# A change to a kernel

A Trainium2 kernel in raw Bass. Each change is traced through the code before it is run; then its result is given, and at the end why.

## The inputs

From the reference program:

~~~python
kernel_name = 'mk_flamingo_gated_d2_seqx_r4_2f59e6'
~~~

The reference program's inputs, by name, type and shape:

~~~text
x: float32 [8, 256, 1024]
ctx_4096: float32 [8, 256, 1024]
g_xattn: float32 [2]
g_ffn: float32 [2]
L0_ffn_g_codes: int32 [2752, 1024]
L0_ffn_g_absmax: float32 [2752, 16]
L0_ffn_g_lora_a: float32 [1024, 16]
L0_ffn_g_lora_b: float32 [16, 2752]
L0_ffn_u_codes: int32 [2752, 1024]
L0_ffn_u_absmax: float32 [2752, 16]
L0_ffn_u_lora_a: float32 [1024, 16]
L0_ffn_u_lora_b: float32 [16, 2752]
L0_ffn_d_codes: int32 [1024, 2752]
L0_ffn_d_absmax: float32 [1024, 43]
L0_ffn_d_lora_a: float32 [2752, 16]
L0_ffn_d_lora_b: float32 [16, 1024]
L1_ffn_W: float32 [1024, 1024]
L1_ffn_lora_A: float32 [32, 1024]
L1_ffn_lora_B: float32 [1024, 32]
L1_ffn_magnitude: float32 [1024]
~~~

## The kernel

This version passes the check below. Parts that the changes do not touch are left out, as marked.

~~~python
from contextlib import ExitStack
import numpy as np
import concourse.bass as bass
# ... lines 4 to 11 stand in the diff
P = 128
B, L, D = 8, 256, 1024
TILES = B * L // P
KD = D // P
BANK = 512
EPS = 1e-5
DFF, R0 = 2752, 16
PAIR = 2 * P
PAIRS = -(-DFF // PAIR)
DFF_PAD = PAIRS * PAIR
QBLK = 64
HEADS0 = 8
ROWS0 = L // HEADS0
TOPK = int(2 * np.log(L))
R1 = 32
HALVES = 2
UNITS = 12
TB = B * L // BANK
# ... lines 30 to 35 stand in the diff
       0.7229568362236023, 1.0]
def nf4_lines():
    out = []
    for j in (4, 5, 6, 7, 0, 1, 2, 3):
        s = NF4[2 * j + 1] - NF4[2 * j]
        o = NF4[2 * j] - 2 * j * s
        out.append((s, o) if j >= 4 else (-s, -o))
    return out
def pack_units():
    units = [(m, c, hf) for c in range(2) for m in (0, 1) for hf in range(2)]
    return units + [(2, c, hf) for c in range(2) for hf in range(2)]
FIRST = 1
def settler(passed):
# ... lines 49 to 59 stand in the diff
            return [ctx.enter_context(nc.sbuf_tensor(f"{name}{h}", shape, dt)) for h in range(2)]
        def sem1(name):
            return ctx.enter_context(nc.semaphore(name))
        def sem(name):
            return [sem1(f"{name}{h}") for h in range(2)]
        c_in, eq, ek = sb("c_in", [P, D]), sb("eq", [P, D]), sb("ek", [P, D])
        ekT, cT, rS = sb("ekT", [P, D]), sb("cT", [P, D]), sb("rS", [P, D])
        kvm = sb("kvm", [P, P])
        st, mv, ve, rstd, nmr = sb("st", [P, 12]), sb("mv", [P, 2]), sb("ve", [P, 1]), sb("rstd", [P, 1]), sb("nmr", [P, 1])
        st2, mv2, ve2, rstd2, nmr2 = sb("st2", [P, 12]), sb("mv2", [P, 2]), sb("ve2", [P, 1]), sb("rstd2", [P, 1]), sb("nmr2", [P, 1])
        cm, ncm, ksum, rks = sb("cm", [P, 1]), sb("ncm", [P, 1]), sb("ksum", [P, 1]), sb("rks", [P, 1])
# ... lines 71 to 82 stand in the diff
        stats2_done, mv2_done, ve2_done, rstd2_done, nmr2_done = (sem1(n) for n in ("stats2_done", "mv2_done", "ve2_done", "rstd2_done", "nmr2_done"))
        xn_done, hi_done = sem1("xn_done"), sem1("hi_done")
# ... lines 85 to 103 stand in the diff
                        for h in range(2):
                            pool.wait_ge(mvd, 2 * b + h + 1)
                            settle(pool)
                            pool.tensor_scalar(ve_[h][:], mv_[h][:, 1:2], EPS, None, ALU.add).then_inc(ved, 1)
                            pool.wait_ge(ved, 2 * b + h + 1)
# ... lines 109 to 116 stand in the diff
                        act.wait_ge(out_mm[h], b + FIRST)
                        settle(act)
                        act.activation(eq[h][:], X[:, b * 2 + h, :], ACT.Exp, scale=rstd[h][:], bias=nmr[h][:]).then_inc(eq_done, 1)
                        act.wait_ge(ekT_mm[h], b + FIRST)
                        act.wait_ge(rks_done[h], b + FIRST)
                        act.wait_ge(ncm_done, 2 * b + h + 1)
                        act.activation(ek[h][:], c_in[h][:], ACT.Exp, bias=ncm[h][:], accum_out=ksum[h][:]).then_inc(ek_done, 1)
                    for h in range(2):
                        act.wait_ge(kv_mm[h], b + FIRST)
                        act.wait_ge(cT_mm, 2 * b + h + 1)
                        act.activation(cT[h][:], psT[h][:], ACT.Copy).then_inc(cT_done, 1)
                    for h in range(2):
                        act.wait_ge(xnT_mm[h], b + FIRST)
                        act.wait_ge(nmr2_done, 2 * b + h + 1)
                        settle(act)
                        act.activation(xn[h][:], X[:, b * 2 + h, :], ACT.Identity, scale=rstd2[h][:], bias=nmr2[h][:]).then_inc(xn_done, 1)
# ... lines 133 to 144 stand in the diff
                        pe.wait_ge(ctx_in[h], b * 16 + 16)
                        for k in range(KD):
                            mm = pe.transpose(psT[h][:, k * P:(k + 1) * P], c_in[h][:, k * P:(k + 1) * P], ident[:])
                        mm.then_inc(cT_mm, 1)
                    for h in range(2):
                        pe.wait_ge(t1_done[h], b + FIRST)
                        pe.wait_ge(eq_done, 2 * b + h + 1)
                        for n in range(2):
                            mm = pe.matmul(psS[h][:, n * BANK:(n + 1) * BANK], blk[:], eq[h][:, n * BANK:(n + 1) * BANK], start=True, stop=True)
                        mm.then_inc(sums_done, 1)
                    for h in range(2):
# ... lines 156 to 159 left out
                        mm.then_inc(ekT_mm[h], 1)
                    for h in range(2):
# ... lines 162 to 164 left out
                        mm.then_inc(kv_mm[h], 1)
                    for h in range(2):
# ... lines 167 to 170 left out
                        mm.then_inc(out_mm[h], 1)
                    for h in range(2):
# ... lines 173 to 175 left out
                        mm.then_inc(xnT_mm[h], 1)
            @block.vector
            def _(dve):
                for used in (*rks_done, *lo_done, *t1_done):
                    dve.sem_inc(used, FIRST)
                def stats(b, h, st_, mv_, sd, md):
                    settle(dve)
                    for n in range(2):
                        dve.bn_stats(st_[h][:, 6 * n:6 * n + 6], X[:, b * 2 + h, n * BANK:(n + 1) * BANK]).then_inc(sd, 1)
                    dve.wait_ge(sd, 4 * b + 2 * h + 2)
                    settle(dve)
                    dve.bn_aggr(mv_[h][:], st_[h][:]).then_inc(md, 1)
# ... lines 188 to 194 stand in the diff
                        stats(b, h, st, mv, stats_done, mv_done)
                        dve.wait_ge(ctx_in[h], b * 16 + 16)
                        dve.reduce_max(cm[h][:], c_in[h][:], AX.X).then_inc(cmax_done, 1)
                        dve.wait_ge(cmax_done, 2 * b + h + 1)
                        dve.tensor_scalar(ncm[h][:], cm[h][:], -1.0, None, ALU.mult).then_inc(ncm_done, 1)
                        offset(b, h, mv, rstd, nmr, rstd_done, nmr_done)
                    for h in range(2):
                        dve.wait_ge(ek_done, 2 * b + h + 1)
                        dve.reciprocal(rks[h][:], ksum[h][:]).then_inc(rks_done[h], 1)
                        dve.wait_ge(ekT_mm[h], b + 1 + FIRST)
                        dve.tensor_copy(ekT[h][:], psT[h][:]).then_inc(ekT_done, 1)
                    for h in range(2):
                        dve.wait_ge(sums_done, 2 * b + h + 1)
                        dve.reciprocal(rS[h][:], psS[h][:]).then_inc(rS_done, 1)
                        dve.wait_ge(rks_done[h], b + 1 + FIRST)
                        dve.wait_ge(kv_mm[h], b + 1 + FIRST)
                        dve.scalar_tensor_tensor(kvm[h][:], psT[h][:, 0:P], rks[h][:], blk[:], ALU.mult, ALU.mult).then_inc(kvm_done, 1)
                    for h in range(2):
                        dve.wait_ge(rS_done, 2 * b + h + 1)
                        dve.wait_ge(out_mm[h], b + 1 + FIRST)
                        dve.tensor_tensor(rS[h][:], psS[h][:], rS[h][:], ALU.mult).then_inc(t1_done[h], 1)
                        dve.wait_ge(t1_done[h], b + 1 + FIRST)
                        dve.scalar_tensor_tensor(X[:, b * 2 + h, :], rS[h][:], tg[:, 0:1], X[:, b * 2 + h, :], ALU.mult, ALU.add).then_inc(x_done, 1)
                        dve.wait_ge(x_done, 2 * b + h + 1)
                        stats(b, h, st2, mv2, stats2_done, mv2_done)
# ... lines 220 to 229 stand in the diff
    OPS = 7
    RING = 3
    with ExitStack() as ctx:
        def sb(name, shape, dt=F32):
            return ctx.enter_context(nc.sbuf_tensor(name, shape, dt))
        def sem(name):
            return ctx.enter_context(nc.semaphore(name))
        codes = [sb(f"codes{s}", [P, BANK], I32) for s in range(RING)]
        absm = [sb(f"absm{s}", [P, BANK]) for s in range(RING)]
        line_all = sb("lines", [P, NL, BANK])
        line = [line_all[:, j, :] for j in range(NL)]
        wt = [sb(f"wt{s}", [P, BANK]) for s in range(2)]
# ... lines 242 to 247 left out
        rel = [sb(f"rel{s}", [P, BANK]) for s in range(2)]
        LROWS = 96
        lora_a = sb("lora_a", [LROWS, 3, D], HALF)
        lora_bf = sb("lora_bf", [LROWS, 3, PAIR])
        lora_b = sb("lora_b", [LROWS, 3, PAIR], HALF)
        la_f = line_all[0:LROWS, 0:6, :].rearrange("p (m t) n -> p m (t n)", m=3)
        ps_lora = [ctx.enter_context(nc.psum_tensor(f"ps_lora{s}", [P, BANK], F32)) for s in range(2)]
        ps_ring = [ctx.enter_context(nc.psum_tensor(f"ps_ring{s}", [P, BANK], F32)) for s in range(6)]
        codes_in = [sem(f"codes_in{s}") for s in range(RING)]
        absm_in = [sem(f"absm_in{s}") for s in range(RING)]
        la_in, la_hi, la_done = sem("la_in"), sem("la_hi"), sem("la_done")
        lb_in, lb_hi, lb_done = sem("lb_in"), sem("lb_hi"), sem("lb_done")
        line_done, line_used = sem("line_done"), sem("line_used")
        scaled, wt_done, whi_done, wlo_done = sem("scaled"), sem("wt_done"), sem("whi_done"), sem("wlo_done")
        lora_mm = sem("lora_mm")
        up_mm, rel_done, mul_done, hidhi_done, hidlo_done = (sem(n) for n in ("up_mm", "rel_done", "mul_done", "hidhi_done", "hidlo_done"))
        down_mm, acc_done = sem("down_mm"), sem("acc_done")
# ... lines 265 to 272 left out
        with nc.Block() as block:
            @block.sync
            def _(sp):
                sp.dma_start(la_f, io["lora_a"]).then_inc(la_in, 16)
                def load(j, u, first=False):
                    g = unit_no(j, u)
                    s = u % RING
                    if not first:
                        sp.wait_ge(scaled, g - RING + 1)
                    sp.dma_start(codes[s][:], io["codes"][j, u]).then_inc(codes_in[s], 16)
                    for half in range(2):
                        sp.dma_start(absm[s][half * QBLK:(half + 1) * QBLK, :],
                                     io["absmax"][j, u, half].partition_broadcast(QBLK)).then_inc(absm_in[s], 16)
                def load_lora(j, first=False):
                    if not first:
                        sp.wait_ge(lora_mm, j * UNITS)
                    sp.dma_start(lora_bf[:], io["lora_b"][j]).then_inc(lb_in, 16)
                load_lora(0, first=True)
                for u in range(UNITS):
                    load(0, u, first=u < RING)
                with sp.Fori(1, PAIRS) as j:
                    load_lora(j)
                    for u in range(UNITS):
                        load(j, u)
            @block.scalar
# ... lines 298 to 304 stand in the diff
                    for k, (slope, off) in enumerate(lines_of):
                        if not first:
                            act.wait_ge(line_used, (g - 1) * OPS + (OPS if k in (0, 4) else k if k < 4 else k - 1))
                        act.activation(
                            line[k], codes[u % RING][:], ACT.Copy, bias=off, scale=slope).then_inc(line_done, 1)
                def w_hi(j, u):
                    g = unit_no(j, u)
                    act.wait_ge(wt_done, g + 1)
                    act.activation(dest(u, 0), wt[u % 2][:], ACT.Copy).then_inc(whi_done, 1)
                def relu(j, c, t):
                    n = j * 2 * TB + c * TB + t
                    act.wait_ge(up_mm, n + 1)
                    act.activation(rel[t % 2][:], ps_ring[2 * (t % 2)][:], ACT.Relu).then_inc(rel_done, 1)
                def h_hi(j, c, t):
                    n = j * 2 * TB + c * TB + t
# ... lines 320 to 326 stand in the diff
                    lines(0, u, first=u == 0)
                    if u:
                        w_hi(0, u - 1)
                def pair(j, more):
                    for c in range(2):
                        for t in range(TB):
# ... lines 333 to 343 left out
                            elif more:
                                w_hi(j + 1, t - 1)
                                lines(j + 1, t)
                    if more:
                        for s in range(4):
                            w_hi(j + 1, 3 + s)
                            lines(j + 1, 4 + s)
                with act.Fori(0, PAIRS - 1) as j:
                    pair(j, True)
                pair(PAIRS - 1, False)
            @block.vector
            def _(dve):
# ... lines 356 to 364 stand in the diff
                    for base in (0, 4):
                        for k in range(1, 4):
                            dve.wait_ge(line_done, g * NL + base + k + 1)
# ... lines 368 to 377 left out
                    dve.tensor_tensor(wt[u % 2][:], line[0], line[4], ALU.subtract).then_inc(line_used, 1)
                    n += 1
# ... lines 380 to 389 stand in the diff
                    dve.tensor_tensor(dest(u, 1), wt[u % 2][:], dest(u, 0), ALU.subtract).then_inc(wlo_done, 1)
# ... lines 391 to 397 stand in the diff
                    dve.tensor_tensor(hid_lo[c][:, t * BANK:(t + 1) * BANK], rel[t % 2][:], hid_hi[c][:, t * BANK:(t + 1) * BANK],
                                      ALU.subtract).then_inc(hidlo_done, 1)
                def accumulate(j, n):
# ... lines 401 to 409 stand in the diff
                    if u:
                        w_lo(0, u - 1)
                def pair(j, more):
# ... lines 413 to 428 left out
                    for s in range(4):
                        for n in range(8 * s, 8 * s + 8):
                            if n == 0:
                                dve.wait_ge(acc_done, j * 2 * TILES + FIRST)
# ... lines 433 to 440 left out
            def _(pe):
# ... lines 442 to 522 left out
def phase_autocorrelation(nc, io, res):
    settle = settler(res["passed"])
    X, ident, tg, mhalf = (res[k] for k in ("X", "ident", "tg", "mhalf"))
    CB = BANK
    CH = CB // P
    U = 4
    N = B * 2
    c_d = io["ctx"].rearrange("b (t p) n -> b p t n", p=P)
    with ExitStack() as ctx:
        def sb(name, shape, dt=F32):
            return ctx.enter_context(nc.sbuf_tensor(name, shape, dt))
        def sem(name):
            return ctx.enter_context(nc.semaphore("a_" + name))
        fwd, inv, last = sb("fwd", [P, 2, 3, 2, P]), sb("inv", [P, 5, L]), sb("last", [P, P])
        half_gate = sb("half_gate", [P, 1])
        c_in = [sb(f"a_ctx{s}", [P, 2, D]) for s in range(2)]
# ... lines 539 to 550 left out
        const_in, gate_done = sem("const_in"), sem("gate_done")
        ctx_in = [sem(f"ctx_in{s}") for s in range(2)]
# ... lines 553 to 557 left out
        wT_mm, wT_done, ws_mm, wprod_done, wprod_comb, out_mm, x_done = (sem(n) for n in ("wT_mm", "wT_done", "ws_mm", "wprod_done", "wprod_comb", "out_mm", "x_done"))
        with nc.Block() as block:
            @block.sync
            def _(sp):
                sp.dma_start(fwd[:], io["fwd"]).then_inc(const_in, 16)
                sp.dma_start(inv[:], io["inv"]).then_inc(const_in, 16)
                sp.dma_start(last[:], io["last"]).then_inc(const_in, 16)
                for s in range(2):
                    sp.dma_start(c_in[s][:], c_d[s]).then_inc(ctx_in[s], 16)
                sp.dma_start(res["w1"][:], io["w1"]).then_inc(res["w1_in"], 16)
                with sp.Fori(1, B // 2) as m:
                    for s in range(2):
                        sp.wait_ge(out_mm, 4 * m - 2 + 2 * s + FIRST)
                        sp.dma_start(c_in[s][:], c_d[2 * m + s]).then_inc(ctx_in[s], 16)
            @block.gpsimd
            def _(pool):
                def rstd_of(batch):
                    pool.wait_ge(mv_done, 2 * batch + 2)
                    settle(pool)
                    pool.tensor_scalar(ve[:], mv[:, :, 1], EPS, None, ALU.add).then_inc(ve_done, 1)
                    pool.wait_ge(ve_done, batch + 1)
                    pool.tensor_tensor(rstd[:], ve[:], mhalf[:].to_broadcast([P, 2]), ALU.pow).then_inc(rstd_done, 1)
                def corr_diff(n):
                    pool.wait_ge(prod_done, 4 * n + 4)
                    pool.tensor_tensor(t_ir[:], t_ir[:], t_ri[:], ALU.subtract).then_inc(prod_diff, 1)
                def out_comb(n):
                    for k, (a, b_, op) in enumerate(((e_ri, e_ir, ALU.subtract), (n_rr, n_ii, ALU.add), (n_ri, n_ir, ALU.subtract))):
                        pool.wait_ge(wprod_done, 8 * n + (4, 6, 8)[k] + FIRST)
                        pool.tensor_tensor(a[:], a[:], b_[:], op).then_inc(wprod_comb, 1)
                rstd_of(0)
                corr_diff(0)
                def units(m, more):
                    for r in range(U):
                        n = U * m + r
                        if r % 2 == 0 and (more or r == 0):
                            rstd_of(2 * m + r // 2 + 1)
                        if more or r < U - 1:
                            corr_diff(n + 1)
                        out_comb(n)
                with pool.Fori(0, N // U - 1) as m:
                    units(m, True)
                units(N // U - 1, False)
            @block.scalar
            def _(act):
# ... lines 602 to 624 left out
                def units(m, more):
# ... lines 626 to 639 left out
            def _(pe):
# ... lines 641 to 707 left out
                def units(m, more):
# ... lines 709 to 724 left out
            def _(dve):
# ... lines 726 to 790 left out
                def add(n, m, r):
                    cb = r % 2
                    dve.wait_ge(out_mm, n + 1 + FIRST)
                    for t in range(2):
                        dst = X[:, U * m + 2 * (r // 2) + t, cb * CB:(cb + 1) * CB]
# ... lines 796 to 802 left out
                def units(m, more):
# ... lines 804 to 818 left out
def phase_dora_linear(nc, io, res):
    settle = settler(res["passed"])
    X, ident, tg, mhalf, E, w_in, stored = (res[k] for k in ("X", "ident", "tg", "mhalf", "w1", "w1_in", "stored"))
    out_d = io["out"].rearrange("b (h p) n -> b h p n", p=P)
    with ExitStack() as ctx:
        def sb(name, shape, dt=F32):
            return ctx.enter_context(nc.sbuf_tensor("d_" + name, shape, dt))
        def sb2(name, shape, dt=F32):
            return [sb(f"{name}{h}", shape, dt) for h in range(2)]
        def sem(name):
            return ctx.enter_context(nc.semaphore("d_" + name))
# ... lines 830 to 841 stand in the diff
        lora_mm, E_done, norm_done, rnorm_done, scaled = (sem(n) for n in ("lora_mm", "E_done", "norm_done", "rnorm_done", "scaled"))
        wT_mm, whi_done, wlo_done, gain_done, row_mm, row_done = (sem(n) for n in ("wT_mm", "whi_done", "wlo_done", "gain_done", "row_mm", "row_done"))
        stats_done, mv_done, ve_done, rstd_done, nmr_done, xn_done, hi_done = (
            sem(n) for n in ("stats_done", "mv_done", "ve_done", "rstd_done", "nmr_done", "xn_done", "hi_done"))
        T_mm, lo_done, out_mm, prod_done, x_done = (sem2(n) for n in ("T_mm", "lo_done", "out_mm", "prod_done", "x_done"))
        def following(b, h, steps):
            return b + (h + steps) // 2, (h + steps) % 2
        with nc.Block() as block:
            @block.sync
            def _(sp):
                for dst, name in ((la, "lora1_a"), (lb, "lora1_b"), (mag, "mag")):
                    sp.dma_start(dst[:], io[name]).then_inc(small_in, 16)
                with sp.Fori(0, B) as b:
                    for h in range(2):
                        sp.wait_ge(x_done[h], 2 * b + 2)
                        sp.dma_start(out_d[b, h], X[:, 2 * b + h, :]).then_inc(stored, 16)
                sp.wait_ge(stored, 16 * TILES)
            @block.gpsimd
            def _(pool):
                def rstd_of(b, h):
                    pool.wait_ge(mv_done, 2 * b + h + 1)
                    settle(pool)
                    pool.tensor_scalar(ve[h][:], mv[h][:, 1:2], EPS, None, ALU.add).then_inc(ve_done, 1)
                    pool.wait_ge(ve_done, 2 * b + h + 1)
                    pool.tensor_tensor(rstd[h][:], ve[h][:], mhalf[:], ALU.pow).then_inc(rstd_done, 1)
                for h in range(2):
                    rstd_of(0, h)
                for o in range(KD):
                    pool.wait_ge(norm_done, o + 1)
                    pool.tensor_tensor(rnorm[:, o:o + 1], norm2[:, o:o + 1], mhalf[:], ALU.pow).then_inc(rnorm_done, 1)
                with pool.Fori(1, B) as b:
                    for h in range(2):
                        rstd_of(b, h)
            @block.scalar
            def _(act):
                def normed(b, h):
                    act.wait_ge(T_mm[h], b + FIRST)
                    act.wait_ge(nmr_done, 2 * b + h + 1)
                    settle(act)
                    act.activation(xn[h][:], X[:, 2 * b + h, :], ACT.Identity, scale=rstd[h][:], bias=nmr[h][:]).then_inc(xn_done, 1)
                def high(b, h):
                    act.wait_ge(out_mm[h], 2 * b + FIRST)
                    act.wait_ge(T_mm[h], b + 1 + FIRST)
                    act.activation(x_hi[h][:], psT[h][:], ACT.Copy, scale=LN_SCALE).then_inc(hi_done, 1)
                for h in range(2):
                    normed(0, h)
                for o in range(KD + 1):
                    if o < KD:
                        act.wait_ge(E_done, o + 1)
                        if o:
                            act.wait_ge(norm_done, o)
                        act.activation(sq[:], E[:, o, :], ACT.Square, accum_out=norm2[:, o:o + 1]).then_inc(norm_done, 1)
                    if o >= 1:
                        act.wait_ge(wT_mm, o)
                        act.activation(w_hi[:, :, (o - 1) * P:o * P], psT[(o - 1) % 2][:].rearrange("p (k t) -> p k t", k=KD),
                                       ACT.Copy, scale=W_SCALE).then_inc(whi_done, 1)
                def batch(b, more):
                    for h in range(2):
                        if more or h == 0:
                            high(*following(b, h, 1))
                        if more:
                            normed(*following(b, h, 2))
                high(0, 0)
                with act.Fori(0, B - 1) as b:
                    batch(b, True)
                batch(B - 1, False)
            @block.tensor
            def _(pe):
# ... lines 910 to 961 left out
            def _(dve):
# ... lines 963 to 976 left out
                def add(b, h):
# ... lines 978 to 990 left out
                for o in range(KD + 2):
# ... lines 992 to 997 left out
                    if o >= 2:
                        dve.wait_ge(whi_done, o - 1)
                        cols = slice((o - 2) * P, (o - 1) * P)
                        dve.scalar_tensor_tensor(w_lo[:, :, cols], psT[(o - 2) % 2][:].rearrange("p (k t) -> p k t", k=KD), W_SCALE,
                                                 w_hi[:, :, cols], ALU.mult, ALU.subtract).then_inc(wlo_done, 1)
# ... lines 1003 to 1013 left out
                with dve.Fori(0, B - 1) as b:
                    batch(b, True)
                batch(B - 1, False)
def build(nc, io):
    with ExitStack() as ctx:
        def sb(name, shape, dt=F32):
            return ctx.enter_context(nc.sbuf_tensor(name, shape, dt))
        res = {"X": sb("X", [P, TILES, D]), "ident": sb("ident", [P, P]), "blk": sb("blk", [P, P]),
# ... lines 1022 to 1027 stand in the diff
            phase_linear_attention(nc, io, res)
            phase_nf4_ffn(nc, io, res)
        res["w1"], res["w1_in"] = sb("w1", [P, KD, D]), ctx.enter_context(nc.semaphore("w1_in"))
        phase_autocorrelation(nc, io, res)
        phase_dora_linear(nc, io, res)
def layouts(inputs):
    a = {k: np.asarray(v) for k, v in inputs.items()}
    padf = DFF_PAD - DFF
    kk = KD // 2
# ... lines 1037 to 1046 stand in the diff
    for u, (m, c, hf) in enumerate(units):
        if m < 2:
            cc, ss = gate_up[m]
            codes[:, u] = cc[:, c, :, hf].transpose(0, 3, 2, 1).reshape(PAIRS, P, BANK)
            absmax[:, u] = ss[:, c, :, hf].transpose(0, 3, 2, 1).reshape(PAIRS, 2, BANK)
        else:
            codes[:, u] = dc[hf, :, :, c].transpose(1, 2, 0)
# ... lines 1054 to 1072 stand in the diff
        "x": a["x"], "ctx": a["ctx_4096"], "g_xattn": a["g_xattn"], "g_ffn": a["g_ffn"],
        "ident": np.eye(P, dtype=np.float32), "blk": np.kron(np.eye(P // ROWS0), np.ones((ROWS0, ROWS0))).astype(np.float32),
        "codes": codes, "absmax": absmax, "lora_a": lora_a, "lora_b": lora_b,
    }
    return {k: np.ascontiguousarray(v) for k, v in arrays.items()}
def kernel(**inputs):
# ... lines 1079 to 1081 left out
    arrays, io = {}, {}
    for name, arr in layouts(inputs).items():
        arrays[f"in_{name}"] = arr
        io[name] = nc.dram_tensor(f"in_{name}", arr.shape, mybir.dt.from_np(arr.dtype), kind="ExternalInput").ap()
    io["out"] = nc.dram_tensor("out_0", (B, L, D), F32, kind="ExternalOutput").ap()
# ... lines 1087 to 1089 left out
~~~

## The check

Each version is built for the chip and then run in the instruction-level simulator with its race detector on. The run must end, and the outputs must be finite and agree with the reference within bounds. A version can fail by a data race, a semaphore race, a deadlock, NaN or inf, wrong values, a read of memory that it has not written, or a refusal by the build. The simulator fills memory that was never written with NaN and refuses most reads of bytes that still belong to an earlier tile. The race detector takes semaphore waits and drains, with what follows from them, as order. Queue order serves between TensorE's matmuls and transposes, except in the row-tile case below; on another engine it does not order a compute instruction's write after an earlier compute instruction's read, whatever the distance. It also counts as data races, when nothing orders them, two engines on one PSUM bank and 32-partition quadrant, reads included; two matmuls from different row tiles of one tiling mode into one bank and quadrant; and two Pool instructions in which different Q7 cores both read or both write the same 16 partitions, the cores being counted from each operand's start partition. A wait on an engine's compute instruction covers its earlier compute instructions. Most reads of SBUF or PSUM bytes last written under another tensor's name are refused, padding included.

## Change 1, to the kernel above

~~~diff
--- before.py
+++ after.py
@@ -4,8 +4,7 @@
 from concourse import mybir
 F32 = mybir.dt.float32
 I32 = mybir.dt.int32
-HALF = mybir.dt.bfloat16
-FINE = mybir.dt.float16
+HALF = mybir.dt.float16
 ALU = mybir.AluOpType
 ACT = mybir.ActivationFunctionType
 AX = mybir.AxisListType
@@ -30,6 +29,7 @@
 BIG = 3.0e38
 W_SCALE = 2.0 ** 12
 LN_SCALE = 2.0 ** 6
+WMAX, ABMAX, HMAX = 2.0 ** 13, 2.0 ** 13, 2.0 ** 15
 NF4 = [-1.0, -0.6961928009986877, -0.5250730514526367, -0.39491748809814453, -0.28444138169288635,
        -0.18477343022823334, -0.09105003625154495, 0.0, 0.07958029955625534, 0.16093020141124725,
        0.2461123019456863, 0.33791524171829224, 0.44070982933044434, 0.5626170039176941,
@@ -49,11 +49,110 @@
     def settle(engine):
         engine.sem_inc(passed, 1)
     return settle
+def phase_prepare(nc, io, res):
+    X, ident, blk, tg, mhalf, gates, x_in = (res[k] for k in ("X", "ident", "blk", "tg", "mhalf", "gates", "x_in"))
+    x_d = io["x"].rearrange("b (h p) n -> b h p n", p=P)
+    NQ, NA, NB = io["bound_q"].shape[-1], KD, DFF_PAD // P
+    TINY = 1e-30
+    with ExitStack() as ctx:
+        def sb(name, shape, dt=F32):
+            return ctx.enter_context(nc.sbuf_tensor("p_" + name, shape, dt))
+        def sem(name):
+            return ctx.enter_context(nc.semaphore("p_" + name))
+        q, a, b = sb("q", [P, 3, NQ]), sb("a", [P, 3, NA, R0]), sb("b", [P, 3, NB, R0])
+        a_rows, b_cols = sb("a_rows", [P, 3, NA]), sb("b_cols", [P, 3, NB])
+        own, every, norms = sb("own", [P, 12]), sb("every", [P, 12]), sb("norms", [P, 12])
+        top, diag, ones, half = sb("top", [9, 1]), sb("diag", [9, 9]), sb("ones", [P, P]), sb("half", [P, 1])
+        M, N, rM, rN, ab, rab, abp, ratio, nn = (sb(n, [P, k]) for n, k in (
+            ("M", 3), ("N", 3), ("rM", 3), ("rN", 3), ("ab", 2), ("rab", 2), ("abp", 1), ("ratio", 3), ("nn", 1)))
+        ps_top = ctx.enter_context(nc.psum_tensor("ps_top", [9, P], F32))
+        ps_all = ctx.enter_context(nc.psum_tensor("ps_all", [P, 12], F32))
+        bound_in, const_in, gates_in, const_set = sem("bound_in"), sem("const_in"), sem("gates_in"), sem("const_set")
+        squared, step, top_mm, all_mm, norms_done, tanh_done = (sem(n) for n in ("squared", "step", "top_mm", "all_mm", "norms_done", "tanh_done"))
+        OWN, DIAG, EVERY = 6, 8, 9
+        with nc.Block() as block:
+            @block.sync
+            def _(sp):
+                for dst, name in ((q, "bound_q"), (a, "bound_a"), (b, "bound_b")):
+                    sp.dma_start(dst[:], io[name]).then_inc(bound_in, 16)
+                sp.dma_start(ident[:], io["ident"]).then_inc(const_in, 16)
+                sp.dma_start(blk[:], io["blk"]).then_inc(const_in, 16)
+                for n, g in enumerate(("g_xattn", "g_ffn")):
+                    sp.dma_start(gates[:, 2 * n:2 * n + 2], io[g].partition_broadcast(P)).then_inc(gates_in, 16)
+                with sp.Fori(0, B) as i:
+                    for h in range(2):
+                        sp.dma_start(X[:, i * 2 + h, :], x_d[i, h]).then_inc(x_in[h], 16)
+            @block.gpsimd
+            def _(pool):
+                pool.memset(mhalf[:], -0.5).then_inc(const_set, 1)
+                pool.memset(half[:], 0.5).then_inc(const_set, 1)
+                pool.memset(ones[:], 1.0).then_inc(const_set, 1)
+                pool.wait_ge(const_set, 3)
+                pool.wait_ge(step, EVERY)
+                pool.tensor_tensor(norms[:], every[:], half[:].to_broadcast([P, 12]), ALU.pow).then_inc(norms_done, 1)
+            @block.scalar
+            def _(act):
+                act.wait_ge(bound_in, 48)
+                for t in (q, a, b):
+                    act.activation(t[:], t[:], ACT.Square).then_inc(squared, 1)
+                act.wait_ge(gates_in, 32)
+                act.activation(tg[:], gates[:], ACT.Tanh).then_inc(tanh_done, 1)
+            @block.tensor
+            def _(pe):
+                pe.wait_ge(const_in, 32)
+                pe.wait_ge(step, OWN)
+                pe.matmul(ps_top[:], own[:, 0:9], ident[:], start=True, stop=True).then_inc(top_mm, 1)
+                pe.wait_ge(const_set, 3)
+                pe.matmul(ps_all[:, 9:12], ones[:], own[:, 9:12], start=True, stop=True)
+                pe.wait_ge(step, DIAG)
+                pe.matmul(ps_all[:, 0:9], ones[0:9, :], diag[:], start=True, stop=True).then_inc(all_mm, 1)
+            @block.vector
+            def _(dve):
+                dve.wait_ge(squared, 3)
+                dve.reduce_max(own[:, 0:3], q[:], AX.X).then_inc(step, 1)
+                dve.reduce_sum(a_rows[:], a[:], AX.X).then_inc(step, 1)
+                dve.reduce_sum(b_cols[:], b[:], AX.X).then_inc(step, 1)
+                dve.wait_ge(step, 3)
+                dve.reduce_max(own[:, 3:6], a_rows[:], AX.X).then_inc(step, 1)
+                dve.reduce_max(own[:, 6:9], b_cols[:], AX.X).then_inc(step, 1)
+                dve.reduce_sum(own[:, 9:12], a_rows[:], AX.X).then_inc(step, 1)
+                dve.wait_ge(top_mm, 1)
+                dve.reduce_max(top[:], ps_top[:], AX.X).then_inc(step, 1)
+                dve.wait_ge(step, 7)
+                dve.tensor_scalar(diag[:], ident[0:9, 0:9], top[:], None, ALU.mult).then_inc(step, 1)
+                dve.wait_ge(all_mm, 1)
+                dve.tensor_copy(every[:], ps_all[:]).then_inc(step, 1)
+                dve.wait_ge(norms_done, 1)
+                max_q, max_a, max_b, norm_a = (norms[:, 3 * k:3 * k + 3] for k in range(4))
+                dve.tensor_tensor(M[:], max_a, max_b, ALU.mult).then_inc(step, 1)
+                dve.tensor_tensor(N[:], norm_a, max_b, ALU.mult).then_inc(step, 1)
+                dve.reduce_max(ab[:], norms[:, 3:9].rearrange("p (s m) -> p s m", s=2), AX.X).then_inc(step, 1)
+                dve.wait_ge(step, 12)
+                dve.scalar_tensor_tensor(M[:], max_q, TINY, M[:], ALU.max, ALU.add).then_inc(step, 1)
+                dve.tensor_scalar(ratio[:], max_q, D ** 0.5, TINY, ALU.mult, ALU.max).then_inc(step, 1)
+                dve.tensor_scalar(ab[:], ab[:], TINY, None, ALU.max).then_inc(step, 1)
+                dve.wait_ge(step, 15)
+                dve.tensor_tensor(N[:], ratio[:], N[:], ALU.add).then_inc(step, 1)
+                dve.reciprocal(rM[:], M[:]).then_inc(step, 1)
+                dve.reciprocal(rab[:], ab[:]).then_inc(step, 1)
+                dve.tensor_tensor(abp[:], ab[:, 0:1], ab[:, 1:2], ALU.mult).then_inc(step, 1)
+                dve.wait_ge(step, 19)
+                dve.reciprocal(rN[:], N[:]).then_inc(step, 1)
+                dve.tensor_tensor(nn[:], N[:, 0:1], N[:, 1:2], ALU.mult).then_inc(step, 1)
+                dve.tensor_scalar(res["w_scale"][:], rM[:], WMAX, None, ALU.mult).then_inc(step, 1)
+                dve.tensor_scalar(res["ab_scale"][:], rab[:], ABMAX, None, ALU.mult).then_inc(step, 1)
+                dve.wait_ge(step, 23)
+                dve.tensor_scalar(res["lora_gain"][:], res["w_scale"][:], abp[:], ABMAX ** -2, ALU.mult, ALU.mult).then_inc(step, 1)
+                dve.tensor_tensor(ratio[:], M[:], rN[:], ALU.mult).then_inc(step, 1)
+                dve.scalar_tensor_tensor(nn[:], M[:, 2:3], D / (WMAX * HMAX), nn[:], ALU.mult, ALU.mult).then_inc(step, 1)
+                dve.wait_ge(step, 26)
+                dve.scalar_tensor_tensor(res["hid_gain"][:], ratio[:, 0:1], HMAX / (D * WMAX ** 2 * LN_SCALE ** 2), ratio[:, 1:2], ALU.mult, ALU.mult).then_inc(step, 1)
+                dve.wait_ge(tanh_done, 1)
+                dve.tensor_tensor(res["ffn_gain"][:], nn[:], tg[:, 2:3], ALU.mult).then_inc(step, 1)
+                dve.wait_ge(step, 28)
 def phase_linear_attention(nc, io, res):
     settle = settler(res["passed"])
-    X, xT_hi, xT_lo, ident, blk, tg, mhalf, gates = (
-        res[k] for k in ("X", "xT_hi", "xT_lo", "ident", "blk", "tg", "mhalf", "gates"))
-    x_d = io["x"].rearrange("b (h p) n -> b h p n", p=P)
+    X, xT_hi, xT_lo, ident, blk, tg, mhalf = (res[k] for k in ("X", "xT_hi", "xT_lo", "ident", "blk", "tg", "mhalf"))
     c_d = io["ctx"].rearrange("b (h p) n -> b h p n", p=P)
     with ExitStack() as ctx:
         def sb(name, shape, dt=F32):
@@ -71,12 +170,9 @@
         xn = sb("xn", [P, D])
         psS = [ctx.enter_context(nc.psum_tensor(f"psS{h}", [P, D], F32)) for h in range(2)]
         psT = [ctx.enter_context(nc.psum_tensor(f"psT{h}", [P, D], F32)) for h in range(2)]
-        const_in = ctx.enter_context(nc.semaphore("const_in"))
-        gates_in = ctx.enter_context(nc.semaphore("gates_in"))
-        mhalf_set = ctx.enter_context(nc.semaphore("mhalf_set"))
-        tanh_done = ctx.enter_context(nc.semaphore("tanh_done"))
-        x_in, ctx_in, rks_done, ekT_mm, kv_mm, out_mm, t1_done, xnT_mm, lo_done = (
-            sem(n) for n in ("x_in", "ctx_in", "rks_done", "ekT_mm", "kv_mm", "out_mm", "t1_done", "xnT_mm", "lo_done"))
+        x_in = res["x_in"]
+        ctx_in, rks_done, ekT_mm, kv_mm, out_mm, t1_done, xnT_mm, lo_done = (
+            sem(n) for n in ("ctx_in", "rks_done", "ekT_mm", "kv_mm", "out_mm", "t1_done", "xnT_mm", "lo_done"))
         stats_done, mv_done, ve_done, rstd_done, nmr_done = (sem1(n) for n in ("stats_done", "mv_done", "ve_done", "rstd_done", "nmr_done"))
         cmax_done, ncm_done, eq_done, ek_done, sums_done, rS_done = (sem1(n) for n in ("cmax_done", "ncm_done", "eq_done", "ek_done", "sums_done", "rS_done"))
         cT_mm, cT_done, ekT_done, kvm_done, x_done = (sem1(n) for n in ("cT_mm", "cT_done", "ekT_done", "kvm_done", "x_done"))
@@ -85,19 +181,12 @@
         with nc.Block() as block:
             @block.sync
             def _(sp):
-                sp.dma_start(ident[:], io["ident"]).then_inc(const_in, 16)
-                sp.dma_start(blk[:], io["blk"]).then_inc(const_in, 16)
-                for n, g in enumerate(("g_xattn", "g_ffn")):
-                    sp.dma_start(gates[:, 2 * n:2 * n + 2], io[g].partition_broadcast(P)).then_inc(gates_in, 16)
                 with sp.Fori(0, B) as b:
                     for h in range(2):
                         sp.wait_ge(ekT_mm[h], b + FIRST)
-                        sp.dma_start(X[:, b * 2 + h, :], x_d[b, h]).then_inc(x_in[h], 16)
                         sp.dma_start(c_in[h][:], c_d[b, h]).then_inc(ctx_in[h], 16)
             @block.gpsimd
             def _(pool):
-                pool.memset(mhalf[:], -0.5).then_inc(mhalf_set, 1)
-                pool.wait_ge(mhalf_set, 1)
                 with pool.Fori(0, B) as b:
                     for mv_, ve_, rs_, mvd, ved, rsd in ((mv, ve, rstd, mv_done, ve_done, rstd_done),
                                                         (mv2, ve2, rstd2, mv2_done, ve2_done, rstd2_done)):
@@ -109,8 +198,6 @@
                             pool.tensor_tensor(rs_[h][:], ve_[h][:], mhalf[:], ALU.pow).then_inc(rsd, 1)
             @block.scalar
             def _(act):
-                act.wait_ge(gates_in, 32)
-                act.activation(tg[:], gates[:], ACT.Tanh).then_inc(tanh_done, 1)
                 with act.Fori(0, B) as b:
                     for h in range(2):
                         act.wait_ge(nmr_done, 2 * b + h + 1)
@@ -133,12 +220,11 @@
                     for h in range(2):
                         act.wait_ge(xnT_mm[h], b + 1 + FIRST)
                         settle(act)
-                        act.activation(xT_hi[:, :, bass.ds(b * L + h * P, P)], psT[h][:].rearrange("p (k t) -> p k t", k=KD), ACT.Copy).then_inc(hi_done, 1)
+                        act.activation(xT_hi[:, :, bass.ds(b * L + h * P, P)], psT[h][:].rearrange("p (k t) -> p k t", k=KD), ACT.Copy, scale=LN_SCALE).then_inc(hi_done, 1)
             @block.tensor
             def _(pe):
                 for used in (*ekT_mm, *out_mm, *kv_mm, *xnT_mm):
                     pe.sem_inc(used, FIRST)
-                pe.wait_ge(const_in, 32)
                 with pe.Fori(0, B) as b:
                     for h in range(2):
                         pe.wait_ge(lo_done[h], b + FIRST)
@@ -188,7 +274,6 @@
                 def offset(b, h, mv_, rs_, nm_, rsd, nmd):
                     dve.wait_ge(rsd, 2 * b + h + 1)
                     dve.scalar_tensor_tensor(nm_[h][:], mv_[h][:, 0:1], -1.0, rs_[h][:], ALU.mult, ALU.mult).then_inc(nmd, 1)
-                dve.wait_ge(tanh_done, 1)
                 with dve.Fori(0, B) as b:
                     for h in range(2):
                         dve.wait_ge(x_in[h], b * 16 + 16)
@@ -220,10 +305,11 @@
                         offset(b, h, mv2, rstd2, nmr2, rstd2_done, nmr2_done)
                     for h in range(2):
                         dve.wait_ge(hi_done, 2 * b + h + 1)
-                        dve.tensor_tensor(xT_lo[:, :, bass.ds(b * L + h * P, P)], psT[h][:].rearrange("p (k t) -> p k t", k=KD),
-                                          xT_hi[:, :, bass.ds(b * L + h * P, P)], ALU.subtract).then_inc(lo_done[h], 1)
+                        dve.scalar_tensor_tensor(xT_lo[:, :, bass.ds(b * L + h * P, P)], psT[h][:].rearrange("p (k t) -> p k t", k=KD), LN_SCALE,
+                                                 xT_hi[:, :, bass.ds(b * L + h * P, P)], ALU.mult, ALU.subtract).then_inc(lo_done[h], 1)
 def phase_nf4_ffn(nc, io, res):
-    X, xT_hi, xT_lo, tg = (res[k] for k in ("X", "xT_hi", "xT_lo", "tg"))
+    X, xT_hi, xT_lo = (res[k] for k in ("X", "xT_hi", "xT_lo"))
+    w_scale, ab_scale, lora_gain, hid_gain, ffn_gain = (res[k] for k in ("w_scale", "ab_scale", "lora_gain", "hid_gain", "ffn_gain"))
     units = pack_units()
     lines_of = nf4_lines()
     NL = len(lines_of)
@@ -298,7 +384,7 @@
             def _(act):
                 def lora_parts(j):
                     act.wait_ge(lb_in, j * 16 + 16)
-                    act.activation(lora_b[:], lora_bf[:], ACT.Copy).then_inc(lb_hi, 1)
+                    act.activation(lora_b[:], lora_bf[:], ACT.Copy, scale=ab_scale[0:LROWS, 1:2]).then_inc(lb_hi, 1)
                 def lines(j, u, first=False):
                     g = unit_no(j, u)
                     act.wait_ge(codes_in[u % RING], (j * (UNITS // RING) + u // RING) * 16 + 16)
@@ -320,7 +406,7 @@
                     act.wait_ge(mul_done, n + 1)
                     act.activation(hid_hi[c][:, t * BANK:(t + 1) * BANK], rel[t % 2][:], ACT.Copy).then_inc(hidhi_done, 1)
                 act.wait_ge(la_in, 16)
-                act.activation(lora_a[:], la_f, ACT.Copy).then_inc(la_hi, 1)
+                act.activation(lora_a[:], la_f, ACT.Copy, scale=ab_scale[0:LROWS, 0:1]).then_inc(la_hi, 1)
                 act.wait_ge(la_done, 1)
                 lora_parts(0)
                 for u in range(8):
@@ -356,9 +442,10 @@
                 dve.sem_inc(acc_done, FIRST)
                 def lora_parts(j):
                     dve.wait_ge(lb_hi, j + 1)
-                    dve.tensor_tensor(lora_b[64:96], lora_bf[64:96], lora_b[64:96], ALU.subtract).then_inc(lb_done, 1)
+                    dve.scalar_tensor_tensor(lora_b[64:96], lora_bf[64:96], ab_scale[64:96, 1:2], lora_b[64:96], ALU.mult, ALU.subtract).then_inc(lb_done, 1)
                 def weights(j, u):
                     g = unit_no(j, u)
+                    m = units[u][0]
                     n = 0
                     def used():
                         return g * OPS + n
@@ -380,10 +467,10 @@
                     dve.wait_ge(line_used, used())
                     c = j * (UNITS // RING) + u // RING
                     dve.wait_ge(absm_in[u % RING], c * 32 + 32)
-                    dve.tensor_tensor(wt[u % 2][:], wt[u % 2][:], absm[u % RING][:], ALU.mult).then_inc(scaled, 1)
+                    dve.scalar_tensor_tensor(wt[u % 2][:], wt[u % 2][:], w_scale[:, m:m + 1], absm[u % RING][:], ALU.mult, ALU.mult).then_inc(scaled, 1)
                     dve.wait_ge(scaled, g + 1)
                     dve.wait_ge(lora_mm, g + 1)
-                    dve.tensor_tensor(wt[u % 2][:], wt[u % 2][:], ps_lora[u % 2][:], ALU.add).then_inc(wt_done, 1)
+                    dve.scalar_tensor_tensor(wt[u % 2][:], ps_lora[u % 2][:], lora_gain[:, m:m + 1], wt[u % 2][:], ALU.mult, ALU.add).then_inc(wt_done, 1)
                 def w_lo(j, u):
                     g = unit_no(j, u)
                     dve.wait_ge(whi_done, g + 1)
@@ -391,7 +478,7 @@
                 def mul(j, c, t):
                     n = j * 2 * TB + c * TB + t
                     dve.wait_ge(rel_done, n + 1)
-                    dve.tensor_tensor(rel[t % 2][:], rel[t % 2][:], ps_ring[2 * (t % 2) + 1][:], ALU.mult).then_inc(mul_done, 1)
+                    dve.scalar_tensor_tensor(rel[t % 2][:], ps_ring[2 * (t % 2) + 1][:], hid_gain[:], rel[t % 2][:], ALU.mult, ALU.mult).then_inc(mul_done, 1)
                 def h_lo(j, c, t):
                     n = j * 2 * TB + c * TB + t
                     dve.wait_ge(hidhi_done, n + 1)
@@ -401,9 +488,9 @@
                     i, hf = n // HALVES, n % HALVES
                     dve.wait_ge(down_mm, j * 2 * TILES + n + 1)
                     dst = X[:, i, hf * BANK:(hf + 1) * BANK]
-                    dve.scalar_tensor_tensor(dst, ps_ring[n % 6][:], tg[:, 2:3], dst, ALU.mult, ALU.add).then_inc(acc_done, 1)
+                    dve.scalar_tensor_tensor(dst, ps_ring[n % 6][:], ffn_gain[:], dst, ALU.mult, ALU.add).then_inc(acc_done, 1)
                 dve.wait_ge(la_hi, 1)
-                dve.tensor_tensor(lora_a[32:64], la_f[32:64], lora_a[32:64], ALU.subtract).then_inc(la_done, 1)
+                dve.scalar_tensor_tensor(lora_a[32:64], la_f[32:64], ab_scale[32:64, 0:1], lora_a[32:64], ALU.mult, ALU.subtract).then_inc(la_done, 1)
                 lora_parts(0)
                 for u in range(8):
                     weights(0, u)
@@ -830,12 +917,12 @@
         def sem2(name):
             return [sem(f"{name}{h}") for h in range(2)]
         sq = sb("sq", [P, D])
-        w_hi, w_lo = sb("w_hi", [P, KD, D], FINE), sb("w_lo", [P, KD, D], FINE)
+        w_hi, w_lo = sb("w_hi", [P, KD, D], HALF), sb("w_lo", [P, KD, D], HALF)
         la, lb = sb("la", [P, D]), sb("lb", [P, D])
         mag, norm2, rnorm, gain = sb("mag", [P, KD]), sb("norm2", [P, KD]), sb("rnorm", [P, KD]), sb("gain", [P, KD])
         gain_row = sb("gain_row", [P, D])
         st, mv, ve, rstd, nmr = sb2("st", [P, 12]), sb2("mv", [P, 2]), sb2("ve", [P, 1]), sb2("rstd", [P, 1]), sb2("nmr", [P, 1])
-        xn, x_hi, x_lo, prod = sb2("xn", [P, D]), sb2("x_hi", [P, D], FINE), sb2("x_lo", [P, D], FINE), sb2("prod", [P, D])
+        xn, x_hi, x_lo, prod = sb2("xn", [P, D]), sb2("x_hi", [P, D], HALF), sb2("x_lo", [P, D], HALF), sb2("prod", [P, D])
         psT = [ctx.enter_context(nc.psum_tensor(f"d_psT{h}", [P, D], F32)) for h in range(2)]
         psO = [ctx.enter_context(nc.psum_tensor(f"d_psO{h}", [P, D], F32)) for h in range(2)]
         small_in = sem("small_in")
@@ -1022,6 +1109,10 @@
                "tg": sb("tg", [P, 4]), "gates": sb("gates", [P, 4]), "mhalf": sb("mhalf", [P, 1])}
         res["passed"] = ctx.enter_context(nc.semaphore("passed"))
         res["stored"] = ctx.enter_context(nc.semaphore("stored"))
+        res["x_in"] = [ctx.enter_context(nc.semaphore(f"x_in{h}")) for h in range(2)]
+        for name, n in (("w_scale", 3), ("ab_scale", 2), ("lora_gain", 3), ("hid_gain", 1), ("ffn_gain", 1)):
+            res[name] = sb(name, [P, n])
+        phase_prepare(nc, io, res)
         with ExitStack() as inner:
             res["xT_hi"] = inner.enter_context(nc.sbuf_tensor("xT_hi", [P, KD, B * L], HALF))
             res["xT_lo"] = inner.enter_context(nc.sbuf_tensor("xT_lo", [P, KD, B * L], HALF))
@@ -1037,10 +1128,11 @@
     units = pack_units()
     codes = np.zeros((PAIRS, UNITS, P, BANK), np.int32)
     absmax = np.zeros((PAIRS, UNITS, 2, BANK), np.float32)
-    gate_up = []
+    gate_up, absmax_of = [], []
     for m in ("g", "u"):
         c = np.pad(a[f"L0_ffn_{m}_codes"], ((0, padf), (0, 0)))
         s = np.pad(a[f"L0_ffn_{m}_absmax"], ((0, padf), (0, 0)))
+        absmax_of.append(s)
         gate_up.append((c.reshape(PAIRS, 2, P, 2, kk, P), s.reshape(PAIRS, 2, P, 2, kk, 2)))
     dc = np.pad(a["L0_ffn_d_codes"], ((0, 0), (0, padf))).reshape(2, BANK, PAIRS, 2, P)
     ds = np.pad(a["L0_ffn_d_absmax"], ((0, 0), (0, padf // QBLK))).reshape(2, BANK, PAIRS, 2, 2)
@@ -1054,19 +1146,25 @@
             absmax[:, u] = ds[hf, :, :, c].transpose(1, 2, 0)
     lora_a = np.zeros((96, 3, D), np.float32)
     lora_b = np.zeros((PAIRS, 96, 3, PAIR), np.float32)
+    bound_a, bound_b = np.zeros((P, 3, KD, R0), np.float32), np.zeros((P, 3, DFF_PAD // P, R0), np.float32)
     for m, name in enumerate(("g", "u", "d")):
         la, lb = a[f"L0_ffn_{name}_lora_a"], a[f"L0_ffn_{name}_lora_b"]
         wide, long = (la.T, lb) if m < 2 else (lb, la.T)
-        long = np.pad(long, ((0, 0), (0, padf))).reshape(R0, PAIRS, PAIR).transpose(1, 0, 2)
+        long = np.pad(long, ((0, 0), (0, padf)))
+        bound_a[:, m] = wide.T.reshape(KD, P, R0).transpose(1, 0, 2)
+        bound_b[:, m] = long.T.reshape(-1, P, R0).transpose(1, 0, 2)
+        long = long.reshape(R0, PAIRS, PAIR).transpose(1, 0, 2)
         for g in range(3):
             lora_a[32 * g:32 * g + R0, m] = wide
             lora_b[:, 32 * g:32 * g + R0, m] = long
+    bound_q = np.stack([s.reshape(P, -1) for s in (*absmax_of, np.pad(a["L0_ffn_d_absmax"], ((0, 0), (0, padf // QBLK))))], 1)
     fwd, inv = spectra()
     last = np.zeros((P, P), np.float32)
     last[P - 1] = 1.0
     lora1_a, lora1_b = np.zeros((P, D), np.float32), np.zeros((P, D), np.float32)
     lora1_a[:R1], lora1_b[:R1] = a["L1_ffn_lora_A"], a["L1_ffn_lora_B"].T
     arrays = {
+        "bound_q": bound_q, "bound_a": bound_a, "bound_b": bound_b,
         "lora1_a": lora1_a, "lora1_b": lora1_b, "mag": a["L1_ffn_magnitude"].reshape(KD, P).T,
         "w1": a["L1_ffn_W"].reshape(KD, P, D).transpose(1, 0, 2),
         "fwd": fwd, "inv": inv, "last": last,
~~~

### Trace

1. The hunks in order.
 - `HALF` becomes float16 and `FINE` goes. `WMAX, ABMAX, HMAX` are new.
 - A new `phase_prepare` has buffers q, a, b, own, every, norms and others, PSUM `ps_top` and `ps_all`, and semaphores `step`, `top_mm`, `all_mm`, `norms_done`, `x_in`.
 - `phase_linear_attention` loses the loads of ident, blk, gates and X, the memset, the tanh, and the waits on `const_in` and `tanh_done`. `xT_hi` and `xT_lo` gain `LN_SCALE`.
 - `phase_nf4_ffn` gets pointer scales in the LoRA parts, weights, mul and accumulate.
 - `phase_dora_linear` only renames the dtype.
 - `build` adds the `x_in` pair and five small gain tiles. `layouts` adds `bound_q`, `bound_a`, `bound_b`.

2. Host shapes. DFF=2752, PAIR=256, so PAIRS=11 and DFF_PAD=2816. The padded gate absmax has 2816·16=45056 values, or 352 per partition. The down absmax is 1024 rows of 44, again 45056. The stack on axis 1 gives [128,3,352]. `bound_a` is [128,3,8,16]: `wide.T` is [1024,16], reshaped to 8×128×16. `bound_b` has 2816/128=22 groups. All three match q, a and b.

3. The DVE counter `step`. Three reductions give 1 to 3, then `wait_ge(step, 3)`. The writes of own[3:6], own[6:9] and own[9:12] give 6=OWN, which PE awaits. top gives 7 and is awaited. diag gives 8=DIAG, the copy to every gives 9=EVERY. M, N and ab reach 12; M, ratio and ab 15; N, rM, rab and abp 19; rN, nn, w_scale and ab_scale 23; lora_gain, ratio and nn 26; hid_gain 27; ffn_gain 28. Each wait names the reached count, and only DVE increments `step`. Could `ratio` be overwritten while still read? Its reader is increment 16 and its rewrite follows the wait for 23, so that closes.

4. Cycle test in the prepare phase. PE waits for 6, DVE for `top_mm`, PE for 8, DVE for `all_mm`, Pool for 9, DVE for `norms_done`. Each awaited instruction precedes the next wait, so no cycle exists. ident on DVE (`ident[0:9, 0:9]`) has no own wait, but DVE waited for `top_mm`, whose matmul follows PE's `wait_ge(const_in, 32)`. `half` is written on Pool and covered by `const_set` 3. ACT waits for 48, the sum of all three loads, before squaring.

5. PSUM in the prepare phase. `ps_all[:, 9:12]` is written with start=True, then `ps_all[:, 0:9]` with start=True. The second clears the written-bits of the bank, but the Trainium skill's "PSUM — Partial Sum Buffer" says bits are cleared and not data, and nothing accumulates later, so the columns survive. Do `ps_top` (512 bytes) and `ps_all` (48 bytes) share a bank? If they do, `reduce_max(top[:], ps_top[:])` on DVE is unordered with PE's write of `ps_all[:, 9:12]`, both touching quadrant 0. The printed code does not say whether the builder pads each PSUM tensor to a bank, so this stays a possibility only.

6. Arithmetic. `matmul(ps_top, own[:, 0:9], ident)` gives own transposed, [9,128]. Its maxima go on the diagonal, and `ones[0:9]` broadcasts them to 128 partitions. The norms are roots through `half`. The weight scale is WMAX/M. The LoRA product carries ABMAX²/(ab0·ab1), undone by `lora_gain` = w_scale·abp·ABMAX^-2. Gate times up carries WMAX²·LN_SCALE²/(M0·M1); times `hid_gain` this leaves HMAX/(D·N0·N1), which bounds the hidden value by 32768, inside fp16. The down sum carries HMAX·WMAX/(D·N0·N1·M2), undone by `nn`·tg. A normalised x is at most 32 in size, times 64 gives 2048. The values close.

7. Changed operands in the FFN. `wt` now takes `ps_lora` as the one PSUM tensor input with a [P,1] pointer from SBUF, and `mul` does likewise with `ps_ring`. One PSUM tensor input per instruction is kept. `lora_a[32:64]`, `la_f[32:64]` and `ab_scale[32:64, 0:1]` start in the same quadrant. ACT Copy with a per-partition scale: the page "ScalarE activation tables" states that bias and scale work as immediates or per-partition pointers whichever table is read.

8. Removed waits. PE itself waited for `const_in` 32 in the prepare phase, Pool waited for its own memset, and DVE waited for `tanh_done` before `ffn_gain`. These orders precede the same engines' later work.

9. X loads. Formerly each trip did `sp.wait_ge(ekT_mm[h], b + FIRST)` and then `dma_start(X...).then_inc(x_in[h], 16)`. For b=1 the wait needed 2, which PE gives after batch 0's chain, and DVE had already passed `x_in` 16 in that batch, as `ekT_mm` depends on `eq_done` through `sums_done` or a similar chain, with its middle lines left out. At most one X load per semaphore was then outstanding.
 Now the loop is:
 `with sp.Fori(0, B) as i:` / `sp.dma_start(X[:, i * 2 + h, :], x_d[i, h]).then_inc(x_in[h], 16)`
 with no wait. Eight loads on `x_in[0]` and eight on `x_in[1]` can be in flight together.

10. Are they finished before the reader? DVE in the next phase does `dve.wait_ge(x_in[h], b * 16 + 16)`. No instruction of the prepare block waits on `x_in`. In the later phases `w1_in` is likewise carried over a block end and kept as a semaphore in `res`, so the code treats such loads as outliving the block. At b=0, h=0 the wait is for 16, while the eight loads can bring up to 128.

11. Does one queue order them? The skill's "DMA: Bandwidth & Descriptors" warns that two DMAs in flight on one semaphore can satisfy the wait early, since the count is a sum over engines that finish independently. Say engines 0 to 7 finish loads i=0 and i=1 while engines 8 to 15 finish none: `x_in[0]` reads 16, and X[:, 0, :] is incomplete on the other partitions. For a middle trip, b=3, the wait for 64 can be met with increments of load 4. Only the last, 128, is exact. Distinct slices of X do not help, because the semaphore is what tells them apart. bound_in, const_in and gates_in also collect several loads, but are waited at their full total, so this flaw is confined to `x_in`.

12. Weighing. The wait for 16 on `x_in[0]` can be met by increments of different loads, with nothing between them, whatever the other engines do. It follows from printed lines. The shared bank of step 5 would come earlier, but depends on the allocator. If the detector takes same-queue loads as ordered and the banks are apart, the version would pass. The forecast is a semaphore race at `dve.wait_ge(x_in[h], b * 16 + 16)`.

Verdict before the run: it fails with a semaphore race (chance of passing: 36 in 100).

### Result

The version failed with a semaphore race.

~~~text
SemaphoreRace: DVE (I-453) waits for semaphore $102 x_in0 >= 16, which can be met by SP (I-76) (incremented it to 16) and also by SP (I-76) (incremented it to 128): on hardware the wait may pass after either.
~~~

## Trying a fix

Steps 9 to 11 found this fault. SP I-76 is the unpaced X load in `phase_prepare`, which takes `x_in0` from 16 up to 128. DVE I-453 is `dve.wait_ge(x_in[h], b * 16 + 16)`, asking for 16 in batch 0. A repair needs a wait that counts every load in flight; the reader's line supplies it alone.

~~~diff
--- before.py
+++ after.py
@@ -277,5 +277,5 @@
                 with dve.Fori(0, B) as b:
                     for h in range(2):
-                        dve.wait_ge(x_in[h], b * 16 + 16)
+                        dve.wait_ge(x_in[h], B * 16)
                         stats(b, h, st, mv, stats_done, mv_done)
                         dve.wait_ge(ctx_in[h], b * 16 + 16)
~~~

Each of the two semaphores receives exactly eight loads of 16, so a wait for 128 leaves no uncounted increment. The loads wait for nothing in the attention phase, so no cycle arises, and ACT reads X only behind DVE's statistics. No space is added. The remaining risks are a second fault hidden behind this one, or values outside the bounds after the new scaling. Chance of passing: 77 in 100.

The patched version passed the check.

The run confirms that a wait for the full 128 removes the race; the patched version was not run on a chip. The patch cures the fault and keeps the unpaced loads. It gives up an overlap: statistics of batch 0 on `X[:, h, :]` now wait for all eight loads of that half. The sentence above that a repair needs a wait that counts every load in flight is too strict. The load loop in `phase_prepare` could instead wait for the previous load on the same `x_in[h]`. Each uncounted increment would then be ordered after the counted ones. That version was not run, and it would pace the loads again.

## Why change 1 failed

The Trainium skill's "DMA: Bandwidth & Descriptors" gives the rule: engines finish independently, and two in-flight DMAs on one semaphore can fill a count early. The page reports stale partitions measured on trn2, so a chip can be harmed too, with `bn_stats` reading an incomplete X. Before the change, `sp.wait_ge(ekT_mm[h], b + FIRST)` kept each next X load back until PE had worked on the previous batch.

The trace in hindsight. The forecast before the first run was right. Steps 9 to 11 decided it and hold.

Step 9 left the old protection to "a similar chain". The printed lines give it: PE runs `pe.wait_ge(eq_done, 2 * b + h + 1)` before the matmul that raises `ekT_mm[h]`, and ACT's `eq` waits for `nmr_done`, which comes after DVE's wait on `x_in[h]`.

Step 5's doubt about `ps_top` and `ps_all` sharing a bank was open. The patched version keeps those lines and passed the check, so the checker saw no conflict there. Step 12's reservation about same-queue loads is settled by the message: the detector does not take them as ordered.

To carry over. When a change moves loads out of a loop whose wait paced them, check each consumer that still waits for a partial count: a partial count identifies what has landed only if every increment that it leaves out is ordered after the wait or after the increments that it counts. Where DMAs on one semaphore are in flight together without such an order, wait for their full total.
